# A change to a kernel

A Trainium2 kernel in raw Bass. Each change is traced through the code before it is run; then its result is given, and at the end why.

## The inputs

From the reference program:

~~~python
kernel_name = 'mk_seq_postln_d2_jaxref_r8_5dfd17'
~~~

The reference program's inputs, by name, type and shape:

~~~text
L0_attn_x: float32 [2, 1024, 128]
L0_attn_basis_q: float32 [32, 128]
L0_attn_phase_q: float32 [128, 32]
L0_attn_amp_q: float32 [128, 32]
L0_attn_basis_k: float32 [32, 128]
L0_attn_phase_k: float32 [128, 32]
L0_attn_amp_k: float32 [128, 32]
L0_attn_basis_v: float32 [32, 128]
L0_attn_phase_v: float32 [128, 32]
L0_attn_amp_v: float32 [128, 32]
L0_attn_basis_o: float32 [32, 128]
L0_attn_phase_o: float32 [128, 32]
L0_attn_amp_o: float32 [128, 32]
L0_ffn_router_w: float32 [128, 8]
L0_ffn_w1: float32 [8, 128, 512]
L0_ffn_b1: float32 [8, 512]
L0_ffn_w2: float32 [8, 512, 128]
L0_ffn_b2: float32 [8, 128]
L0_ffn_sw1: float32 [128, 512]
L0_ffn_sb1: float32 [512]
L0_ffn_sw2: float32 [512, 128]
L0_ffn_sb2: float32 [128]
L1_attn_W_in: float32 [128, 512]
L1_attn_conv_w: float32 [256, 1, 4]
L1_attn_conv_b: float32 [256]
L1_attn_W_x: float32 [256, 40]
L1_attn_W_dt: float32 [8, 256]
L1_attn_b_dt: float32 [256]
L1_attn_A_log: float32 [256, 16]
L1_attn_D: float32 [256]
L1_attn_W_out: float32 [256, 128]
L1_ffn_cn_w1: float32 [128, 128]
L1_ffn_cn_b1: float32 [128]
L1_ffn_cn_w2: float32 [128, 64]
L1_ffn_cn_b2: float32 [64]
L1_ffn_cn_w3: float32 [64, 32]
L1_ffn_cn_b3: float32 [32]
L1_ffn_cn_w4: float32 [32, 1]
L1_ffn_cn_b4: float32 [1]
L1_ffn_gc_w1: float32 [128, 64]
L1_ffn_gc_b1: float32 [64]
L1_ffn_gc_w2: float32 [64, 32]
L1_ffn_gc_b2: float32 [32]
L1_ffn_gc_w3: float32 [32, 1]
L1_ffn_gc_b3: float32 [1]
L1_ffn_adaptive_range: float32 [1]
~~~

## The kernel

This version passes the check below. Parts that the changes do not touch are left out, as marked.

~~~python
from contextlib import ExitStack
import concourse.bass as bass
from concourse import mybir
F32 = mybir.dt.float32
BF16 = mybir.dt.bfloat16
I32 = mybir.dt.int32
ALU = mybir.AluOpType
ACT = mybir.ActivationFunctionType
AX = mybir.AxisListType.X
P = 128
B, L, C = 2, 1024, 128
NTOK = B * L
NT = NTOK // P
CH = 512
NCH = NTOK // CH
HEADS, HD, HARM = 16, 8, 32
UNITS = B * HEADS
ROWS = 9 * HD
TOP = 8 * HD
UNIT_LOADED, TWIN_LOADED = 6 * 16, 4 * 16
ALL_UNITS = UNITS // 4 * UNIT_LOADED
KT = L // P
SCALE = HD ** -0.5
EPS = 1e-5
TWO_PI = 6.283185307179586
PI_HI = 6.28125
PI_MID = 0.0019350051879882812
PI_LO = TWO_PI - PI_HI - PI_MID
ROUND = 12582912.0
EXP, FF, CAP = 8, 512, 640
FT, ST = FF // P, CAP // P
SLOTS = EXP * CAP
SHARED_SCALE = 0.1
EXP_FLOOR = -87.3
GATE_EPS = 1.1920929e-07
DIN, ST_N, TAPS, RANK = 256, 16, 4, 8
DT = DIN // P
# ... lines 38 to 43 stand in the diff
ARENA = 33 * 1024
B1_ROW, SB1_ROW, CONVB_ROW, BDT_ROW, D_ROW, CNB1_ROW, BROWS = 0, 32, 36, 38, 40, 42, 43
NPROB = 4
ITEMS, T_AT = 17, 4
MAXT_READ = 16 + T_AT + 1
LAST_READ = 16 + ITEMS + ITEMS * (UNITS - 2) + 1
class Chain:
    def __init__(self, eng, sem):
        self.eng, self.sem, self.n = eng, sem, 0
    def __call__(self, ins):
        self.mark(ins)
        self.wait()
    def mark(self, ins):
        ins.then_inc(self.sem, 1)
        self.n += 1
        return ins
    def wait(self):
        self.eng.wait_ge(self.sem, self.n)
def build(nc, a, out):
    ctx = ExitStack()
    with ctx:
        def sb(name, shape, dt=F32):
            return ctx.enter_context(nc.sbuf_tensor(name, shape, dt))
        def sem(name):
            return ctx.enter_context(nc.semaphore(name))
        def dram(name, shape, dt=F32):
            return nc.dram_tensor(name, shape, dt, kind="Internal").ap()
        pair = [ctx.enter_context(nc.psum_tensor(f"pair{i}", [P, 2 * CH], F32)) for i in range(4)]
        bank = [pair[i // 2][:, (i % 2) * CH:(i % 2 + 1) * CH] for i in range(8)]
        ring_bank, pv_bank, st_pair = bank[0:3], bank[3], pair[2:4]
        q_parts_d = dram("q_parts_d", [UNITS, 3, HD, L], BF16)
        k_parts_d = dram("k_parts_d", [UNITS, HD, 3, L], BF16)
# ... lines 76 to 82 stand in the diff
        ident = sb("ident", [P, P])
        ident_b = sb("ident_b", [P, P], BF16)
        xnum = sb("xnum", [P, NT, C + 1])
        xres = xnum[:, :, 0:C]
        xT = sb("xT", [P, NTOK])
        wph = sb("wph", [P, 4, HARM])
        wam = sb("wam", [P, 4, HARM])
        wtmp = sb("wtmp", [P, 3, P])
        basis = sb("basis", [P, C])
        wcosT = sb("wcosT", [P, P])
        weff = sb("weff", [P, 4, C])
        expand = sb("expand", [P, B * 4, P])
        AR = sb("arena", [P, ARENA])
        used = [0]
        def ar(nfloat):
            at = used[0]
            used[0] += nfloat
            assert used[0] <= ARENA, used[0]
            return AR[:, at:at + nfloat]
        q_split = ar(3 * NTOK // 2).bitcast(BF16).rearrange("p (a n) -> p a n", a=3)
        k_split = ar(3 * NTOK // 2).bitcast(BF16).rearrange("p (a n) -> p a n", a=3)
        resid = ar(NTOK).rearrange("p (c n) -> p c n", c=4)
        vtok = ar(NT * HEADS * HD).rearrange("p (b h k d) -> p b h k d", b=B, h=HEADS, k=KT)
        qbuf = ar(4 * L // 2).bitcast(BF16).rearrange("p (s n) -> p s n", s=4)
        kbuf = ar(4 * L // 2).bitcast(BF16).rearrange("p (s n) -> p s n", s=4)
        q2 = ar(4 * L // 2).bitcast(BF16).rearrange("p (s n) -> p s n", s=4)
        k2 = ar(4 * CH // 2).bitcast(BF16).rearrange("p (s n) -> p s n", s=4)
        probs = ar(NPROB * L).rearrange("p (s n) -> p s n", s=NPROB)
        vst = ar(2 * KT * 32).rearrange("p (s k m) -> p s k m", s=2, k=KT)
        pvs = ar(2 * CH).rearrange("p (s n) -> p s n", s=2)
        mx = ar(2 * 16).rearrange("p (s t h) -> p s t h", s=2, t=KT)
        rowmax = ar(2 * 8).rearrange("p (s n) -> p s n", s=2)
        neg1 = ar(8)
# ... lines 116 to 129 left out
        xeT = ar(2 * CAP).rearrange("p (s n) -> p s n", s=2)
        hT = ar(FT * CAP).rearrange("p (f n) -> p f n", f=FT)
        yer = ar(2 * ST * C).rearrange("p (s t c) -> p s t c", s=2, t=ST)
        hsT = ar(2 * FT * CH).rearrange("p (s f n) -> p s f n", s=2, f=FT)
        sw1 = sb("sw1", [P, FF])
        sw2 = sb("sw2", [P, FT, C])
        sb2 = sb("sb2", [P, C])
        b2all = sb("b2all", [P, EXP, C])
        rw = sb("rw", [P, EXP])
        before = sb("before", [P, P], BF16)
        ones_b = sb("ones_b", [P, P], BF16)
        rank = sb("rank", [P, EXP, NT])
        first = sb("first", [P, EXP, NT])
        carry = sb("carry", [P, EXP * NT])
        spill = sb("spill", [P, NT])
        R = {n: sb("r_" + n, [P, EXP, NT]) for n in ("lg", "ls", "ex", "gates", "t1", "t2")}
        RW = {n: sb("rw_" + n, [P, 2, EXP, NT]) for n in ("mask", "incl", "pos", "keep", "t")}
        mask_b = sb("mask_b", [P, 2, EXP, NT], BF16)
        rt = sb("rt", [P, 6, NT])
        rt2 = sb("rt2", [P, 6, 2, NT])
        cap1 = sb("cap1", [P, EXP])
        slot_i = sb("slot_i", [P, 2, NT], I32)
        slot_n = sb("slot_n", [P, EXP, ST])
        second = sb("second", [P, EXP, ST])
        vacant = sb("vacant", [P, EXP, ST])
        number = sb("number", [P, 2, ST])
        vrow = sb("vrow", [P, ST])
        back_i = sb("back_i", [P, 2, ST], I32)
        used[0] = 0
        uu = ar(B * DT * L).rearrange("p (g n) -> p g n", g=B * DT)
        delta = ar(B * DT * L).rearrange("p (g n) -> p g n", g=B * DT)
        du = ar(B * DT * L).rearrange("p (g n) -> p g n", g=B * DT)
        gate = ar(B * DT * L).rearrange("p (g n) -> p g n", g=B * DT)
# ... lines 163 to 168 stand in the diff
        Bs = ar(HRING * L).rearrange("p (s n) -> p s n", s=HRING)
        used[0] = ring0
        sp_w = ar(4 * L).rearrange("p (s n) -> p s n", s=4)
        bc_r = ar(NTOK)
        bc_p2 = ar(NTOK // 2).bitcast(BF16)
        used[0] = ring0 + 2 * HRING * L
        b_rows = ar(NTOK)
        dA_pair, c_pair, y_pair = (pair[0], pair[2]), pair[1], pair[3]
        used[0] = 0
        m1 = ar(NTOK).rearrange("p (c n) -> p c n", c=NCH)
        m2 = ar(2 * CH).rearrange("p (g n) -> p g n", g=2)
        m3 = ar(CH)
        tf = ar(NTOK).rearrange("p (c n) -> p c n", c=NCH)
        tw_in = ar(NTOK).rearrange("p (c n) -> p c n", c=NCH)
        tw_s = ar(NTOK).rearrange("p (c n) -> p c n", c=NCH)
        base = ar(NTOK).rearrange("p (c n) -> p c n", c=NCH)
        prod = ar(NTOK).rearrange("p (c n) -> p c n", c=NCH)
        U_PAIR, GATE_PAIR, DELTA_PAIR, BC_PAIR = (0, 1, 0, 3), (2, 3, 2, 2), (0, 3, 2, 0), (1, 1)
        win = sb("win", [P, 2 * DIN])
        convw = sb("convw", [P, DT, TAPS])
        wx = sb("wx", [P, DT, RANK + 2 * ST_N])
        wx3 = sb("wx3", [P, DT, 104])
        wdt = sb("wdt", [P, DIN])
        alog = sb("alog", [P, DT, ST_N])
        wout = sb("wout", [P, DT, C])
        sel = sb("sel", [96, 2 * ST_N, P], BF16)
        cw1, cw2, cw3, cw4 = (sb(f"cw{j + 1}", [P, n]) for j, n in enumerate((P, P // 2, P // 4, 1)))
        cb2, cb3, cb4 = sb("cb2", [P, 1]), sb("cb3", [P, 1]), sb("cb4", [P, 1])
        gw = [sb(f"gw{j}", sh) for j, sh in ((1, [P, 64]), (2, [64, 32]), (3, [32, 1]))]
        gb1, gb2, gb3 = sb("gb1", [64, 1]), sb("gb2", [32, 1]), sb("gb3", [P, 1])
        w4b, gw3b = sb("w4b", [P, P]), sb("gw3b", [32, P])
        rng = sb("rng", [P, 1])
        sgn = sb("sgn", [P, 1])
# ... lines 202 to 206 left out
        def one(tile, g):
            return tile[:, bass.ds(g, 1), :].rearrange("p o n -> p (o n)")
        S = {}
        def s_(name):
            if name not in S:
                S[name] = sem(name)
            return S[name]
# ... lines 214 to 229 left out
        def _(sp):
# ... lines 231 to 234 left out
            for row, n, src in ((B1_ROW, 32, a["L0_ffn_b1"].rearrange("e (f p) -> (e f) p", p=P)),
# ... lines 236 to 240 left out
                sp.dma_start(brow[row:row + n, :], src).then_inc(s_("brow_loaded"), 16)
            sp.dma_start(sw1[:, :], a["L0_ffn_sw1"]).then_inc(s_("ffn_loaded"), 16)
            sp.dma_start(sw2[:, :, :], a["L0_ffn_sw2"].rearrange("(f p) c -> p f c", p=P)).then_inc(s_("ffn_loaded"), 16)
            sp.dma_start(sb2[:, :], bass.AP(tensor=a["L0_ffn_sb2"].tensor, offset=0, ap=[[0, P], [1, C]]))\
                .then_inc(s_("ffn_loaded"), 16)
            sp.dma_start(b2all[:, :, :], bass.AP(tensor=a["L0_ffn_b2"].tensor, offset=0, ap=[[0, P], [C, EXP], [1, C]]))\
# ... lines 247 to 249 left out
            for dst, src in ((win[:, :], a[m + "W_in"]),
                             (convw[:, :, :], bass.AP(tensor=a[m + "conv_w"].tensor, offset=0, ap=[[TAPS, P], [P * TAPS, DT], [1, TAPS]])),
# ... lines 252 to 255 left out
                sp.dma_start(dst, src).then_inc(s_("mixer_loaded"), 16)
            def column(t):
                return t.rearrange("(p o) -> p o", o=1)
            def everywhere(t):
                return bass.AP(tensor=t.tensor, offset=0, ap=[[0, P], [1, 1]])
            for dst, src in [(cw1[:, :], a[f + "cn_w1"]), (cw2[:, :], a[f + "cn_w2"])] + \
# ... lines 262 to 269 left out
                sp.dma_start(dst, src).then_inc(s_("net_loaded"), 16)
            def store_parts(b):
                sp.wait_ge(s_("split_done"), 4 * b + 2)
                for part in range(3):
                    sp.dma_start(bass.AP(tensor=q_parts_d.tensor, offset=(b * HEADS * 3 + part) * HD * L,
# ... lines 275 to 277 left out
                sp.dma_start(bass.AP(tensor=k_parts_d.tensor, offset=b * HEADS * HD * 3 * L, ap=[[3 * L, P], [1, 3 * L]]),
# ... lines 279 to 282 left out
            def load_unit(u, slot):
                for dst, parts, at, ap in (
# ... lines 285 to 290 left out
                    sp.dma_start(dst, bass.AP(tensor=parts.tensor, offset=u * HD * 3 * L + at, ap=ap))\
# ... lines 292 to 295 left out
            def load_heads(u, n, loaded):
                row, b = (u % HEADS) * HD, u // HEADS
                for par in range(2):
                    src = bass.AP(tensor=head_out_d.tensor, offset=(u * 2 + par) * (HD + 1) * L,
                                  ap=[[2 * (HD + 1) * L, n], [L, HD], [1, L]])
                    sp.dma_start(o_par[row:row + n * HD, par, b * L:(b + 1) * L], src).then_inc(s_(loaded), 16)
            def load_dens(b, loaded):
                for par in range(2):
                    src = bass.AP(tensor=head_out_d.tensor, offset=((b * HEADS * 2 + par) * (HD + 1) + HD) * L,
                                  ap=[[L // 4, 4], [2 * (HD + 1) * L, HEADS], [1, L // 4]])
                    sp.dma_start(den[64 * b:64 * b + 64, par, :], src).then_inc(s_(loaded), 16)
            def store_head(u, s, pars=range(2)):
                sp.wait_ge(s_("pv_copied"), u + 2)
                for par in pars:
                    for qh in range(2):
                        g = 2 * par + qh
                        dst = bass.AP(tensor=head_out_d.tensor, offset=((u * 2 + par) * (HD + 1)) * L + qh * CH,
# ... lines 313 to 351 left out
            load_dens(1, "den_loaded1")
            load_heads(UNITS - 4, 4, "o_loaded1")
            def load_weights(e, s):
                sp.dma_start(w1r[:, s, :], bass.AP(tensor=a["L0_ffn_w1"].tensor, offset=e * C * FF, ap=[[FF, C], [1, FF]]))\
                    .then_inc(s_(f"expert_loaded{s}"), 16)
                sp.dma_start(w2r[:, s, :, :], bass.AP(tensor=a["L0_ffn_w2"].tensor, offset=e * FF * C,
                                                      ap=[[C, P], [P * C, FT], [1, C]])).then_inc(s_(f"expert_loaded{s}"), 16)
            def load_slots(e, s):
                sp.dma_start(xer[:, s, :, :], bass.AP(tensor=slot_x_d.tensor, offset=e * CAP * (C + 1),
                                                      ap=[[C + 1, P], [P * (C + 1), ST], [1, C + 1]]))\
                    .then_inc(s_(f"slots_loaded{s}"), 16)
            sp.wait_ge(s_("onorm_ready"), 4)
            for e in range(2):
                load_weights(e, e)
            sp.wait_ge(s_("scattered"), 2 * NT * 16)
            for e in range(2):
                load_slots(e, e)
            def expert_io(i, s):
                e = 2 * i + s
                sp.wait_ge(s_("xeT_done"), e + 1)
                sp.wait_ge(s_("number_kept"), e + 1)
                load_slots(e + 2, s)
                sp.wait_ge(s_("ye_ready"), e + 2)
                load_weights(e + 2, s)
            with sp.Fori(0, EXP // 2 - 1) as i:
                for s in range(2):
                    expert_io(i, s)
            for s in range(2):
                sp.wait_ge(s_(f"ye_stored{s}"), EXP // 2 * ST * 16)
            for gi in range(4):
                for w in range(2):
                    sp.dma_start(picked[:, w, 4 * gi:4 * gi + 4, :],
                                 picked_d[w * NTOK + gi * CH:w * NTOK + (gi + 1) * CH, :].rearrange("(t p) c -> p t c", p=P))\
# ... lines 385 to 398 stand in the diff
                    sp.dma_start(tw_in[dst:dst + 64, 2 * h:2 * h + 2, :].rearrange("p c n -> p (c n)"),
                                 xT[src:src + 64, h * L:(h + 1) * L]).then_inc(s_(f"loaded{h}"), 16)
            for i in range(CYCLES):
                for h in range(B):
                    twist(i, h)
            for gi in range(4):
                sp.wait_ge(s_("x4_ready"), 4 * gi + 4)
                sp.dma_start(out[gi // 2, (gi % 2) * CH:(gi % 2 + 1) * CH, :].rearrange("(t p) c -> p t c", p=P),
                             xres[:, 4 * gi:4 * gi + 4, :]).then_inc(s_("out_stored"), 16)
            sp.wait_ge(s_("out_stored"), 4 * 16)
        @block.gpsimd
        def _(pool):
            g = nc.gpsimd
            ch = Chain(pool, s_("pool_chain"))
            ch(g.memset(ident[:], 0.0))
            g.affine_select(out=ident[:], in_=ident[:], compare_op=ALU.not_equal, fill=1.0, base=0,
                            pattern=[[-1, P]], channel_multiplier=1).then_inc(s_("ident_ready"), 1)
            ch(g.iota(xnum[:, :, C:C + 1].rearrange("p t o -> p (t o)"), pattern=[[P, NT]], base=1, channel_multiplier=1,
                      allow_small_or_imprecise_dtypes=True))
            pool.wait_ge(s_("args_ready"), 1)
            for buf in (qbuf, kbuf):
                ch.mark(g.memset(buf[64:96, :, :].bitcast(F32), 0.0))
            ch.wait()
            g.memset(kbuf[96:99, :, :], 1.0).then_inc(s_("qk_cleared"), 1)
            pool.wait_ge(s_("qk_cleared"), 1)
            ch(g.memset(ident_b[:], 0.0))
            ch(g.affine_select(out=ident_b[:], in_=ident_b[:], compare_op=ALU.not_equal, fill=1.0, base=0,
                               pattern=[[-1, P]], channel_multiplier=1))
            ch.mark(g.memset(neg1[:, :], -1.0))
            ch(g.memset(vst[:, :, :, :], 0.0))
            ch(g.memset(vst[:, :, :, HD:HD + 1], 1.0))
            def stage_v(u, s):
                src = vtok[:, :, :, :, :].rearrange("p b h k d -> p (b h) k d")
                return g.tensor_copy(vst[:, s, :, 0:HD], src[:, bass.ds(u, 1), :, :].rearrange("p o k d -> p (o k) d"))
            def load_twin(u, slot):
                for dst, parts, at, ap in (
# ... lines 435 to 438 left out
                    pool.dma_start(dst, bass.AP(tensor=parts.tensor, offset=u * HD * 3 * L + at, ap=ap))\
# ... lines 440 to 486 left out
            def clear_sel(q):
                ch(g.affine_select(out=sel[:], in_=sel[:], compare_op=ALU.not_equal, fill=1.0, base=-32 * q,
                                   pattern=[[-1, 2 * ST_N], [0, P]], channel_multiplier=1))
# ... lines 490 to 528 left out
            for w in range(2):
                pool.wait_ge(s_("slot_ready"), w + 1)
                for t in range(NT):
                    g.indirect_dma_start(out=slot_x_d[:, :], out_offset=bass.IndirectOffsetOnAxis(ap=slot_i[:, w, t:t + 1], axis=0),
                                         in_=xnum[:, t, :], in_offset=None).then_inc(s_("scattered"), 16)
            def scatter_y(s, k):
                g.indirect_dma_start(out=picked_d[:, :],
                                     out_offset=bass.IndirectOffsetOnAxis(ap=back_i[:, s, k:k + 1], axis=0),
# ... lines 537 to 539 left out
                pool.wait_ge(s_("ye_ready"), 2 * i + s + 2)
                pool.sem_inc(s_("pool_waited"), 1)
                for k in range(ST):
                    scatter_y(s, k)
                pool.wait_ge(s_(f"ye_stored{s}"), ST * 16 * (i + 1))
                pool.sem_inc(s_("ye_left"), 1)
            with pool.Fori(0, EXP // 2 - 1) as i:
                for s in range(2):
                    scatter_expert(i, s)
            scatter_expert(EXP // 2 - 1, 0)
            pool.wait_ge(s_("back_ready"), EXP + 1)
            for k in range(ST):
                pool.wait_ge(s_("ye_ready"), EXP + 1 + k)
                scatter_y(1, k)
            for gi in range(1, 4):
                pool.wait_ge(s_("first_scaled"), gi)
                ag = acc[:, 4 * gi:4 * gi + 4, :]
                g.tensor_tensor(ag, ag, picked[:, 0, 4 * gi:4 * gi + 4, :], ALU.add).then_inc(s_("first_added"), 1)
            pool.wait_ge(s_("mixer_loaded"), 6 * 16)
            for k in range(3):
                ch.mark(g.tensor_copy(wx3[:, :, 32 * k:32 * k + 32], wx[:, :, RANK:RANK + 2 * ST_N]))
            g.tensor_copy(wx3[:, :, 96:104], wx[:, :, 0:RANK]).then_inc(s_("wx3_ready"), 1)
            ch.wait()
            pool.wait_ge(s_("wx3_ready"), 1)
            def small_term(q):
                pool.wait_ge(s_("sp_ln"), q + 1)
                pool.wait_ge(s_("sp_c"), q + 1)
                g.tensor_tensor(sp_l[:, q, :], sp_l[:, q, :], du[:, q, :], ALU.subtract).then_inc(s_("sp_small"), 1)
            small_term(0)
            pool.wait_ge(s_("bc_ready"), B)
            def finish_delta(q):
                pool.wait_ge(s_("sp_small"), q + 1)
                g.tensor_tensor(delta[:, q, :], delta[:, q, :], sp_l[:, q, :], ALU.add).then_inc(s_("later_terms"), 1)
# ... lines 573 to 578 stand in the diff
            for k in range(SCANS):
                q, n = k // ST_N, k % ST_N
                if q > 0 and n == 0:
                    pool.wait_ge(s_("later_terms"), 2 * q)
                pool.wait_ge(s_(f"b_spread{k % HRING}"), 16 * (k // HRING + 1))
                if k >= HRING:
# ... lines 585 to 590 stand in the diff
                    finish_delta(q + 1)
                if q + 1 < B * DT and n == 8:
                    finish_du(q + 1)
        @block.scalar
        def _(act):
            sc = nc.scalar
            ch = Chain(act, s_("act_chain"))
            for b in range(B):
                act.dma_start(xres[:, b * 8:b * 8 + 8, :],
                              a["L0_attn_x"][b].rearrange("(t p) c -> p t c", p=P)).then_inc(s_("x_loaded"), 16)
            for j, n in enumerate("qkvo"):
                act.dma_start(basis[32 * j:32 * j + 32, :], a[f"L0_attn_basis_{n}"]).then_inc(s_("basis_loaded"), 16)
            act.wait_ge(s_("args_ready"), 1)
            sc.activation(wtmp[:, 1, :], wtmp[:, 0, :], ACT.Sin).then_inc(s_("sin_done"), 1)
            for c in range(0, NCH, 2):
                act.wait_ge(s_("xT_done"), c + 1)
                sc.copy(xT[:, c * CH:(c + 1) * CH], bank[c][:, :]).then_inc(s_("xT_copied_a"), 1)
            n = 0
            for b in range(B):
                for w, split in ((0, q_split), (1, k_split)):
                    for c in (2 * b, 2 * b + 1):
                        act.wait_ge(s_("qk_done"), n + 1)
                        sc.copy(split[:, 0, c * CH:(c + 1) * CH], bank[4 * w + c][:, :]).then_inc(s_("part1_done"), 1)
                        act.wait_ge(s_("resid_done"), n + 1)
                        sc.copy(split[:, 1, c * CH:(c + 1) * CH], resid[:, n % 4, :]).then_inc(s_("part2_done"), 1)
                        n += 1
            for c in range(NCH):
                act.wait_ge(s_("v_done"), c + 1)
                b, t0 = c // 2, 4 * (c % 2)
                sc.copy(vtok[:, b, :, t0:t0 + 4, :].rearrange("p h k d -> p k h d"),
                        bank[c][:, :].rearrange("p (k h d) -> p k h d", k=4, h=HEADS)).then_inc(s_("v_copied"), 1)
            act.wait_ge(s_("constants_ready"), 1)
            for k in range(4):
# ... lines 624 to 628 left out
            def exps(G, kt, w):
                act.wait_ge(s_("st_done"), G + 2)
                act.wait_ge(s_("probs_free"), G + 1)
                sc.activation(probs[:, kt % NPROB, :], st_pair[kt % 2][:, :], ACT.Exp, scale=SCALE)\
# ... lines 633 to 636 left out
            def unit(i, s, last):
# ... lines 638 to 644 left out
                sc.copy(pvs[:, s % 2, :], pv_bank).then_inc(s_("pv_copied"), 1)
                if last and s == 3:
                    act.wait_ge(s_("pv_copied"), UNITS + 1)
                    for qh in range(2):
                        dst = bass.AP(tensor=head_out_d.tensor, offset=(u * 2 + 1) * (HD + 1) * L + qh * CH,
# ... lines 650 to 656 left out
            for b in range(B):
                for gi in (2 * b, 2 * b + 1):
                    act.wait_ge(s_("ln_var"), gi + 1)
                    sc.activation(lnv[:, 4 * gi:4 * gi + 4, 1], lnv[:, 4 * gi:4 * gi + 4, 1], ACT.Sqrt).then_inc(s_("ln_sqrt"), 1)
                for c in (2 * b, 2 * b + 1):
                    act.wait_ge(s_("xT_done"), 1 * NCH + c + 1)
                    sc.copy(xT[:, c * CH:(c + 1) * CH], bank[c][:, :]).then_inc(s_("x_turned"), 1)
            act.wait_ge(s_("biasT_ready"), 1)
            act.wait_ge(s_("logits_shifted"), 1)
            sc.activation(R["ex"][:, :, :], R["ls"][:, :, :], ACT.Exp).then_inc(s_("gate_exp"), 1)
            for c in range(NCH):
                if c >= 2:
                    act.wait_ge(s_("shared_done"), c - 1)
                for f in range(FT):
                    act.wait_ge(s_("shared_up"), c * FT + f + 1)
                    sc.activation(hsT[:, c % 2, f, :], bank[f][:, :], ACT.Silu, bias=biasT[:, SB1_ROW + f:SB1_ROW + f + 1])\
                        .then_inc(s_("shared_act"), 1)
            def expert_act(i, s):
                e = 2 * i + s
                act.wait_ge(s_("ye_done"), e + 1)
                for f in range(FT):
                    act.wait_ge(s_("up_done"), FT * e + f + 1)
                    sc.activation(hT[:, f, :].rearrange("p (h n) -> p h n", h=2),
                                  pair[1 + f % 2][:, :].rearrange("p (h n) -> p h n", h=2)[:, :, 0:CAP // 2],
                                  ACT.Silu, bias=biasT[:, bass.ds(FT * e + f, 1)]).then_inc(s_("up_act"), 1)
            with act.Fori(0, EXP // 2) as i:
                for s in range(2):
                    expert_act(i, s)
            act.wait_ge(s_("mask_ready"), 3)
            for gi in range(1, 4):
                act.wait_ge(s_(f"picked{gi}"), 2 * 16)
                for tt in range(4 * gi, 4 * gi + 4):
                    ins = sc.activation(picked[:, 0, tt, :], picked[:, 0, tt, :], ACT.Identity, scale=rt2[:, 4, 0, tt:tt + 1])
                ins.then_inc(s_("first_scaled"), 1)
            def copy_x2T(c):
                act.wait_ge(s_("xT_done"), 2 * NCH + c + 1)
                sc.copy(xT[:, c * CH:(c + 1) * CH], bank[c][:, :]).then_inc(s_("x_turned"), 1)
            for gi in range(4):
                act.wait_ge(s_("ln_var"), 4 + gi + 1)
                sc.activation(lnv[:, 4 * gi:4 * gi + 4, 1], lnv[:, 4 * gi:4 * gi + 4, 1], ACT.Sqrt).then_inc(s_("ln_sqrt"), 1)
                if gi >= 2:
                    copy_x2T(gi - 2)
            def last_tap(q):
                d = q % DT
                act.wait_ge(s_("u_in_done"), q + 1)
                sc.activation(uu[:, q, :], pair[U_PAIR[q]][:, :], ACT.Identity, bias=biasT[:, CONVB_ROW + d:CONVB_ROW + d + 1],
                              scale=convw[:, d, TAPS - 1:TAPS]).then_inc(s_("last_tap"), 1)
            def silu_gate(q):
                act.wait_ge(s_("gate_done"), q + 1)
                sc.activation(gate[:, q, :], pair[GATE_PAIR[q]][:, :], ACT.Silu).then_inc(s_("gate_ready"), 1)
            def silu_u(q):
                act.wait_ge(s_("taps_done"), q + 1)
                sc.activation(uu[:, q, :], uu[:, q, :], ACT.Silu).then_inc(s_("u_ready"), 1)
            def bc_part1(b):
# ... lines 711 to 717 stand in the diff
                sl = slice(b * L, (b + 1) * L)
                sc.copy(bc_p2[0:96, sl], bc_r[0:96, sl]).then_inc(s_("bc_2"), 1)
            def exp_abs(q):
                act.wait_ge(s_("delta_done"), q + 1)
                bias = biasT[:, BDT_ROW + q % 2:BDT_ROW + q % 2 + 1]
                sc.activation(sp_l[:, q, :], pair[DELTA_PAIR[q]][:, :], ACT.Abs, bias=bias).then_inc(s_("sp_abs"), 1)
                act.wait_ge(s_("sp_abs"), q + 1)
                sc.activation(du[:, q, :], sp_l[:, q, :], ACT.Exp, scale=-1.0).then_inc(s_("sp_exp"), 1)
            last_tap(0)
            copy_x2T(2)
            copy_x2T(3)
            silu_gate(0)
            last_tap(1)
            silu_u(0)
            silu_gate(1)
            last_tap(2)
            silu_gate(2)
            silu_u(1)
            last_tap(3)
            silu_u(2)
            bc_part1(0)
            silu_gate(3)
            silu_u(3)
            bc_part2(0)
            act.wait_ge(s_("rate_step"), 1)
            sc.activation(alog[:, :, :], alog[:, :, :], ACT.Exp).then_inc(s_("rate_step"), 1)
            exp_abs(0)
            bc_part1(1)
            exp_abs(1)
            exp_abs(2)
            bc_part2(1)
            exp_abs(3)
            for q in range(B * DT):
                act.wait_ge(s_("sp_exp"), q + 1)
                act.wait_ge(s_("sp_w_ready"), q + 1)
                sc.activation(sp_l[:, q, :], sp_w[:, q, :], ACT.Ln).then_inc(s_("sp_ln"), 1)
            act.wait_ge(s_("rate_step"), 3)
            sc.activation(rt[:, 5, :], rt[:, 0, :], ACT.Exp)
            act.wait_ge(s_("sp_relu"), B * DT)
            for k in range(SCANS):
                q, n = k // ST_N, k % ST_N
                if q == 0 and n == 0:
                    act.wait_ge(s_("first_terms"), 1)
                if q > 0 and n == 0:
                    act.wait_ge(s_("later_terms"), 2 * q - 1)
                if k >= 2:
                    act.wait_ge(s_("h_ready"), k - 1)
                sc.activation(dA_pair[k % 2][:, :], delta[:, q, :], ACT.Exp, scale=alog[:, q % DT, n:n + 1])\
                    .then_inc(s_("dA_ready"), 1)
            def copy_x3T(c):
                act.wait_ge(s_("xT_done"), 3 * NCH + c + 1)
                sc.copy(xT[:, c * CH:(c + 1) * CH], bank[c][:, :]).then_inc(s_("state_ready"), 1)
            for gi in range(4):
                act.wait_ge(s_("ln_var"), 8 + gi + 1)
                sc.activation(lnv[:, 4 * gi:4 * gi + 4, 1], lnv[:, 4 * gi:4 * gi + 4, 1], ACT.Sqrt).then_inc(s_("ln_sqrt"), 1)
# ... lines 773 to 777 left out
            def global_act(n, dst, src, function, bias, scale=1.0):
                act.wait_ge(s_("global_mm"), n + 1)
                sc.activation(dst, src, function, bias=bias, scale=scale).then_inc(s_("global_act"), 1)
            def gelu1(i, h, k):
                act.wait_ge(s_(f"net_mm{h}"), NET_STEPS * i + k + 1)
                sc.activation(m1[:, 2 * h + k, :], bank[2 * h + k][:, :], ACT.Gelu, bias=biasT[:, CNB1_ROW:CNB1_ROW + 1])\
                    .then_inc(s_(f"net_act{h}"), 1)
            def gelu2(i, h):
                act.wait_ge(s_(f"net_mm{h}"), NET_STEPS * i + 3)
                sc.activation(m2[:, h, :], bank[4 + h][:, :], ACT.Gelu, bias=cb2[:, :]).then_inc(s_(f"net_act{h}"), 1)
            def gelu3(i, h):
                rows = slice(64 * h, 64 * h + 64)
                act.wait_ge(s_(f"net_mm{h}"), NET_STEPS * i + 4)
                sc.activation(m3[rows, :], bank[6][rows, :], ACT.Gelu, bias=cb3[rows, :]).then_inc(s_(f"net_act{h}"), 1)
            def tanh(i, h):
                for k in range(2):
                    act.wait_ge(s_(f"net_mm{h}"), NET_STEPS * i + 4 + k + 1)
                    act.wait_ge(s_("state_ready"), NCH * i + 2 * h + 2)
                    sc.activation(tf[:, 2 * h + k, :], bank[2 * h + k][:, :], ACT.Tanh, bias=cb4[:, :], scale=0.5)\
# ... lines 797 to 819 left out
            for gi in range(4):
                act.wait_ge(s_("ln_var"), 12 + gi + 1)
                sc.activation(lnv[:, 4 * gi:4 * gi + 4, 1], lnv[:, 4 * gi:4 * gi + 4, 1], ACT.Sqrt).then_inc(s_("ln_sqrt"), 1)
        @block.vector
        def _(dve):
# ... lines 825 to 881 left out
            def normalise(b, dens, spread_banks):
                rows, sl = slice(64 * b, 64 * b + 64), slice(b * L, (b + 1) * L)
# ... lines 884 to 887 left out
                ch(v.tensor_tensor(o_par[:, 0, sl], o_par[:, 0, sl], o_par[:, 1, sl], ALU.add))
# ... lines 889 to 933 left out
            def place(w):
# ... lines 935 to 950 left out
            place(0)
# ... lines 952 to 963 left out
            place(1)
# ... lines 965 to 989 left out
            def expert_out(e, s, i, last=False):
# ... lines 991 to 1005 left out
                v.tensor_tensor(yer[:, s, :, :], pair[3][:, 0:CAP].rearrange("p (t c) -> p t c", t=ST),
                                b2all[:, bass.ds(e, 1), :].to_broadcast([P, ST, C]), ALU.add).then_inc(s_("ye_ready"), 1)
# ... lines 1008 to 1044 left out
            def bc_rest(b):
                sl = slice(b * L, (b + 1) * L)
                dve.wait_ge(s_("bc_1"), 2 * b + 2)
                v.tensor_tensor(bc_r[0:96, sl], pair[BC_PAIR[b]][0:96, :], bc_parts[0:96, sl], ALU.subtract)\
                    .then_inc(s_("bc_rest"), 1)
            def bc_split(b):
                sl = slice(b * L, (b + 1) * L)
                dve.wait_ge(s_("bc_2"), b + 1)
                dve.wait_ge(s_("bc_rest"), b + 1)
                ch(v.tensor_copy(bc_parts[32:64, sl], bc_p2[32:64, sl]))
                v.tensor_tensor(bc_parts[64:96, sl], bc_r[64:96, sl], bc_p2[64:96, sl], ALU.subtract)\
                    .then_inc(s_("bc_ready"), 1)
            def log_terms(q):
                bias = biasT[:, BDT_ROW + q % 2:BDT_ROW + q % 2 + 1]
                dve.wait_ge(s_("sp_abs"), q + 1)
                v.tensor_scalar(delta[:, q, :], pair[DELTA_PAIR[q]][:, :], bias, 0.0, ALU.add, ALU.max)\
                    .then_inc(s_("sp_relu"), 1)
                dve.wait_ge(s_("sp_exp"), q + 1)
                v.tensor_scalar(sp_w[:, q, :], du[:, q, :], 1.0, None, ALU.add).then_inc(s_("sp_w_ready"), 1)
                dve.wait_ge(s_("sp_w_ready"), q + 1)
                v.scalar_tensor_tensor(du[:, q, :], sp_w[:, q, :], -1.0, du[:, q, :], ALU.add, ALU.subtract)\
                    .then_inc(s_("sp_c"), 1)
            for q in range(B * DT):
                other_taps(q)
            bc_rest(0)
            bc_split(0)
            log_terms(0)
            dve.wait_ge(s_("rate_step"), 2)
            v.tensor_scalar(alog[:, :, :], alog[:, :, :], -1.0, None, ALU.mult).then_inc(s_("rate_step"), 1)
            bc_rest(1)
            log_terms(1)
            log_terms(2)
            bc_split(1)
            log_terms(3)
            dve.wait_ge(s_("sp_relu"), B * DT)
            dve.wait_ge(s_("sp_small"), 1)
            v.tensor_tensor(delta[:, 0, :], delta[:, 0, :], sp_l[:, 0, :], ALU.add).then_inc(s_("first_terms"), 1)
            dve.wait_ge(s_("first_terms"), 1)
            v.tensor_tensor(du[:, 0, :], delta[:, 0, :], uu[:, 0, :], ALU.mult).then_inc(s_("first_terms"), 1)
            dve.wait_ge(s_("sp_ln"), B * DT)
            def scan(k):
# ... lines 1086 to 1097 stand in the diff
                d = q % DT
                dve.wait_ge(s_("y_added"), ST_N * (q + 1))
                v.scalar_tensor_tensor(uu[:, q, :], uu[:, q, :], biasT[:, D_ROW + d:D_ROW + d + 1], y_pair[:, :],
                                       ALU.mult, ALU.add).then_inc(s_("y_read"), 1)
                dve.wait_ge(s_("y_read"), q + 1)
                v.tensor_tensor(gate[:, q, :], gate[:, q, :], uu[:, q, :], ALU.mult).then_inc(s_("y_ready"), 1)
            scan(0)
# ... lines 1105 to 1111 stand in the diff
            dve.wait_ge(s_("net_loaded"), NET_LOADS * 16)
            ch.mark(v.tensor_copy(gw3b[:, :], gw[2][:, 0:1].to_broadcast([32, P])))
            ch.mark(v.tensor_copy(w4b[:, :], cw4[:, 0:1].to_broadcast([P, P])))
            ch(v.tensor_scalar(cb4[:, :], cb4[:, :], 0.5, None, ALU.mult))
            ch(v.tensor_scalar(gb3[:, :], gb3[:, :], 0.5, None, ALU.mult))
            for gi in range(4):
                dve.wait_ge(s_("mixer_out"), gi + 1)
                xg = xres[:, 4 * gi:4 * gi + 4, :]
                ch(v.tensor_tensor(xg, xg, bank[gi][:, :].rearrange("p (t c) -> p t c", t=4), ALU.add))
                ln_start(dve, v, ch, 4 * gi, 4)
                if gi > 0:
                    ln_end(dve, v, ch, 4 * gi - 4, 4, 8 + gi, "x3_ready")
            ln_end(dve, v, ch, 12, 4, 12, "x3_ready")
            for b in range(B):
                dve.wait_ge(s_("state_ready"), 2 * b + 2)
                ch(v.tensor_reduce(gmean[:, 0, b:b + 1], xT[:, b * L:(b + 1) * L], AX, ALU.add))
            v.tensor_scalar(gmean[:, 1, :], gmean[:, 0, :], 1.0 / L, None, ALU.mult).then_inc(s_("mean_ready"), 1)
            ch(v.tensor_scalar(c_in[:, 3, 0:1], rng[:, :], sgn[:, :], 0.3, ALU.mult, ALU.mult))
            dve.wait_ge(s_("global_act"), 3)
            ch(v.tensor_scalar(c_in[:, 0, :], gf[:, :], 0.7, None, ALU.mult))
            ch(v.tensor_scalar(c_in[:, 1, :], c_in[:, 0, :], rng[:, :], 0.1, ALU.mult, ALU.add))
            ch(v.tensor_scalar(c_in[:, 2, :], c_in[:, 1, :], sgn[:, :], None, ALU.mult))
            def half(tile, h):
                return tile[:, 2 * h:2 * h + 2, :].rearrange("p c n -> p (c n)")
            def steady(i, h):
                dve.wait_ge(s_(f"loaded{h}"), ALL_UNITS + 32 * (i + 1))
                dve.wait_ge(s_("state_ready"), NCH * i + 2 * h + 2)
                ch.mark(v.scalar_tensor_tensor(half(base, h), half(tw_in, h), c_in[:, 2, h:h + 1], xT[:, h * L:(h + 1) * L],
                                               ALU.mult, ALU.add))
            def update(i, h):
                for k in range(2):
                    c = 2 * h + k
                    dve.wait_ge(s_(f"net_act{h}"), NET_STEPS * i + 4 + k + 1)
# ... lines 1145 to 1168 left out
        def _(pe):
# ... lines 1170 to 1428 left out
            x2_T(2)
            x2_T(3)
            gate_in(0)
            pe.wait_ge(s_("x_turned"), NCH + 4)
            u_in(1)
            gate_in(1)
            pe.wait_ge(s_("taps_done"), 1)
            u_in(2)
            pe.wait_ge(s_("gate_ready"), 1)
            gate_in(2)
            pe.wait_ge(s_("gate_ready"), 2)
            u_in(3)
            pe.wait_ge(s_("wx3_ready"), 1)
            pe.wait_ge(s_("taps_done"), 2)
            bc(0)
            pe.wait_ge(s_("gate_ready"), 3)
            gate_in(3)
            pe.wait_ge(s_("taps_done"), 3)
            delta_in(0)
            pe.wait_ge(s_("bc_rest"), 1)
            bc(1)
            pe.wait_ge(s_("taps_done"), 4)
            delta_in(1)
            pe.wait_ge(s_("gate_ready"), 4)
            delta_in(2)
            pe.wait_ge(s_("sp_relu"), 1)
            delta_in(3)
            pe.wait_ge(s_("bc_ready"), B)
            pe.wait_ge(s_("sp_relu"), B * DT)
            def spread_c(k):
                at = k // (DT * ST_N) * L
                for h in range(2):
                    ins = t.matmul(c_pair[:, h * CH:(h + 1) * CH], sel[:, ST_N + k % ST_N, :],
# ... lines 1462 to 1484 stand in the diff
                        last = t.matmul(bank[c][:, k * P:(k + 1) * P], gate[:, DT * (c // 2) + d, at:at + P], wout[:, d, :],
                                        start=d == 0, stop=d == DT - 1)
                last.then_inc(s_("mixer_out"), 1)
            for c in range(NCH):
                pe.wait_ge(s_("x3_ready"), 4 * c + 4)
                for k in range(4):
                    last = t.transpose(bank[c][:, k * P:(k + 1) * P], xres[:, 4 * c + k, :], ident[:])
                last.then_inc(s_("xT_done"), 1)
            pe.wait_ge(s_("net_loaded"), NET_LOADS * 16)
            def global_layer(n, w, src, dst):
                if n:
                    pe.wait_ge(s_("global_act"), n)
                else:
                    pe.wait_ge(s_("mean_ready"), 1)
                t.matmul(dst, w, src, start=True, stop=True).then_inc(s_("global_mm"), 1)
            def layer1(i, h, k):
                c = 2 * h + k
                pe.wait_ge(s_("state_ready"), NCH * i + c + 1)
                t.matmul(bank[c][:, :], cw1[:, :], xT[:, c * CH:(c + 1) * CH], start=True, stop=True)\
                    .then_inc(s_(f"net_mm{h}"), 1)
            def layer2(i, h):
                for k in range(2):
                    pe.wait_ge(s_(f"net_act{h}"), NET_STEPS * i + k + 1)
                    last = t.matmul(bank[4 + h][64 * k:64 * k + 64, :], cw2[:, :], m1[:, 2 * h + k, :], start=True, stop=True)
                last.then_inc(s_(f"net_mm{h}"), 1)
            def layer3(i, h):
                pe.wait_ge(s_(f"net_act{h}"), NET_STEPS * i + 3)
                for k in range(2):
                    at = 32 * (2 * h + k)
                    last = t.matmul(bank[6][at:at + 32, :], cw3[64 * k:64 * k + 64, :], m2[64 * k:64 * k + 64, h, :],
                                    start=True, stop=True)
                last.then_inc(s_(f"net_mm{h}"), 1)
# ... lines 1517 to 1571 left out
~~~

## The check

Each version is built for the chip and then run in the instruction-level simulator with its race detector on. The run must end, and the outputs must be finite and agree with the reference within bounds. A version can fail by a data race, a semaphore race, a deadlock, NaN or inf, wrong values, a read of memory that it has not written, or a refusal by the build. The simulator fills memory that was never written with NaN and refuses most reads of bytes that still belong to an earlier tile.

## Change 1, to the kernel above

~~~diff
--- before.py
+++ after.py
@@ -38,6 +38,14 @@
 SCANS = B * DT * ST_N
 HRING = 4
 LOG_RATE_MAX = 80.0
+POOL_WEIGHED = [k for k in range(B * DT * ST_N) if k % 4 == 2 and (k % ST_N > 2 or k > SCANS - ST_N) and k < SCANS - 2]
+DVE_WEIGHED = [k for k in range(B * DT * ST_N) if k not in POOL_WEIGHED]
+def y_order():
+    order = list(range(SCANS))
+    for k in POOL_WEIGHED:
+        order[k], order[k + 1] = k + 1, k
+    return order
+Y_ORDER = y_order()
 CYCLES = 3
 NET_LOADS = 22
 NET_STEPS = 6
@@ -76,7 +84,7 @@
         head_out_d = dram("head_out_d", [UNITS, 2, HD + 1, L])
         slot_x_d = dram("slot_x_d", [SLOTS + NTOK, C + 1])
         picked_d = dram("picked_d", [2 * NTOK + SLOTS, C])
-        b_rows_d = dram("b_rows_d", [B, ST_N, L])
+        b_rows_d = dram("b_rows_d", [B, 2 * ST_N, L])
         brow = sb("brow", [BROWS, P])
         biasT = sb("biasT", [P, BROWS])
         zero = sb("zero", [P, SLOTS // P // 4 * (C + 1)])
@@ -163,6 +171,7 @@
         bc_parts = ar(NTOK // 2).bitcast(BF16)
         low = xT[:, :]
         sp_l = ar(4 * L).rearrange("p (s n) -> p s n", s=4)
+        Cs = sp_l[:, 0, :]
         ring0 = used[0]
         hh = ar(HRING * L).rearrange("p (s n) -> p s n", s=HRING)
         dBu = ar(HRING * L).rearrange("p (s n) -> p s n", s=HRING)
@@ -385,14 +394,22 @@
                         .then_inc(s_(f"picked{gi}"), 16)
             for b in range(B):
                 sp.wait_ge(s_("bc_1"), 2 * b + 1)
-                sp.dma_start(b_rows_d[b], b_rows[0:ST_N, b * L:(b + 1) * L]).then_inc(s_("b_rows_stored"), 16)
+                sp.dma_start(b_rows_d[b], b_rows[0:2 * ST_N, b * L:(b + 1) * L]).then_inc(s_("b_rows_stored"), 16)
+            def row_at(k, first_row):
+                return (k // (DT * ST_N) * 2 * ST_N + first_row + k % ST_N) * L
             sp.wait_ge(s_("b_rows_stored"), B * 16)
             for k in range(SCANS):
                 if k >= HRING:
                     sp.wait_ge(s_("dBu_ready"), k - HRING + 1)
-                b, n = k // (DT * ST_N), k % ST_N
-                sp.dma_start(Bs[:, k % HRING, :], bass.AP(tensor=b_rows_d.tensor, offset=(b * ST_N + n) * L, ap=[[0, P], [1, L]]))\
+                sp.dma_start(Bs[:, k % HRING, :], bass.AP(tensor=b_rows_d.tensor, offset=row_at(k, 0), ap=[[0, P], [1, L]]))\
                     .then_inc(s_(f"b_spread{k % HRING}"), 16)
+                if k - 2 in POOL_WEIGHED:
+                    m = POOL_WEIGHED.index(k - 2)
+                    sp.wait_ge(s_("first_terms"), 1)
+                    if m > 0:
+                        sp.wait_ge(s_("hp_ready"), m)
+                    sp.dma_start(Cs[:, :], bass.AP(tensor=b_rows_d.tensor, offset=row_at(k - 2, ST_N), ap=[[0, P], [1, L]]))\
+                        .then_inc(s_("c_spread"), 16)
             def twist(i, h):
                 sp.wait_ge(s_("state_ready"), NCH * i + 2 * h + 2)
                 for dst, src in ((0, 64), (64, 0)):
@@ -573,6 +590,11 @@
             def finish_du(q):
                 pool.wait_ge(s_("later_terms"), 2 * q - 1)
                 g.tensor_tensor(du[:, q, :], delta[:, q, :], uu[:, q, :], ALU.mult).then_inc(s_("later_terms"), 1)
+            def weigh(k):
+                m = POOL_WEIGHED.index(k)
+                pool.wait_ge(s_("c_spread"), 16 * (m + 1))
+                pool.wait_ge(s_("h_ready"), k + 1)
+                g.tensor_tensor(hh[:, k % HRING, :], hh[:, k % HRING, :], Cs[:, :], ALU.mult).then_inc(s_("hp_ready"), 1)
             pool.wait_ge(s_("first_terms"), 2)
             pool.wait_ge(s_("sp_relu"), B * DT)
             pool.wait_ge(s_("u_ready"), B * DT)
@@ -585,6 +607,8 @@
                     pool.wait_ge(s_("h_ready"), k - HRING + 1)
                 g.tensor_tensor(dBu[:, k % HRING, :], du[:, q, :], Bs[:, k % HRING, :], ALU.mult)\
                     .then_inc(s_("dBu_ready"), 1)
+                if k - 2 in POOL_WEIGHED:
+                    weigh(k - 2)
                 if q + 1 < B * DT and n == 3:
                     small_term(q + 1)
                 if q + 1 < B * DT and n == 5:
@@ -711,7 +735,7 @@
                 act.wait_ge(s_("bc_done"), b + 1)
                 sl, src = slice(b * L, (b + 1) * L), pair[BC_PAIR[b]]
                 sc.copy(low[96:96 + RANK, sl], src[96:96 + RANK, :]).then_inc(s_("low_ready"), 1)
-                sc.copy(b_rows[0:ST_N, sl], src[0:ST_N, :]).then_inc(s_("bc_1"), 1)
+                sc.copy(b_rows[0:2 * ST_N, sl], src[0:2 * ST_N, :]).then_inc(s_("bc_1"), 1)
                 sc.copy(bc_parts[0:96, sl], src[0:96, :]).then_inc(s_("bc_1"), 1)
             def bc_part2(b):
                 act.wait_ge(s_("bc_rest"), b + 1)
@@ -1086,12 +1110,12 @@
                 dve.wait_ge(s_("dA_ready"), k + 1)
                 dve.wait_ge(s_("dBu_ready"), k + 1)
                 if k >= HRING:
-                    dve.wait_ge(s_("y_added"), k - HRING + 1)
+                    dve.wait_ge(s_("y_added"), Y_ORDER.index(k - HRING) + 1)
                 v.tensor_tensor_scan(hh[:, k % HRING, :], dA_pair[k % 2][:, :], dBu[:, k % HRING, :], 0.0, ALU.mult, ALU.add)\
                     .then_inc(s_("h_ready"), 1)
             def weigh(k):
                 dve.wait_ge(s_("h_ready"), k + 1)
-                dve.wait_ge(s_("c_ready"), k + 1)
+                dve.wait_ge(s_("c_ready"), DVE_WEIGHED.index(k) + 1)
                 v.tensor_tensor(hh[:, k % HRING, :], hh[:, k % HRING, :], c_pair[:, :], ALU.mult)\
                     .then_inc(s_("hc_ready"), 1)
             def finish_y(q):
@@ -1105,7 +1129,8 @@
             for k in range(SCANS):
                 if k + 1 < SCANS:
                     scan(k + 1)
-                weigh(k)
+                if k not in POOL_WEIGHED:
+                    weigh(k)
                 if k >= ST_N and k % ST_N == 1:
                     finish_y(k // ST_N - 1)
             finish_y(B * DT - 1)
@@ -1462,23 +1487,27 @@
                                    bc_parts[0:96, at + h * CH:at + (h + 1) * CH], start=True, stop=True)
                 ins.then_inc(s_("c_ready"), 1)
             def add_y(k):
-                n = k % ST_N
-                if n == 0 and k > 0:
+                place = Y_ORDER.index(k) % ST_N
+                if place == 0 and k > 0:
                     pe.wait_ge(s_("y_read"), k // ST_N)
                 for h in range(2):
                     ins = t.matmul(y_pair[:, h * CH:(h + 1) * CH], ident[:], hh[:, k % HRING, h * CH:(h + 1) * CH],
-                                   start=n == 0, stop=n == ST_N - 1)
+                                   start=place == 0, stop=place == ST_N - 1)
                 ins.then_inc(s_("y_added"), 1)
             spread_c(0)
-            for k in range(SCANS):
-                pe.wait_ge(s_("hc_ready"), k + 1)
-                if k + 1 < SCANS:
-                    spread_c(k + 1)
+            for k in Y_ORDER:
+                if k in POOL_WEIGHED:
+                    pe.wait_ge(s_("hp_ready"), POOL_WEIGHED.index(k) + 1)
+                else:
+                    j = DVE_WEIGHED.index(k) + 1
+                    pe.wait_ge(s_("hc_ready"), j)
+                    if j < len(DVE_WEIGHED):
+                        spread_c(DVE_WEIGHED[j])
                 add_y(k)
             for c in range(NCH):
                 pe.wait_ge(s_("y_ready"), DT * (c // 2) + DT)
                 pe.wait_ge(s_("h_ready"), SCANS)
-                pe.wait_ge(s_("hc_ready"), SCANS)
+                pe.wait_ge(s_("hc_ready"), len(DVE_WEIGHED))
                 for k in range(4):
                     at = (c % 2) * CH + k * P
                     for d in range(DT):
~~~

### Trace

1. Hunks in diff order.
   - Module constants: POOL_WEIGHED, DVE_WEIGHED and Y_ORDER, from SCANS.
   - b_rows_d grows to [B, 32, L].
   - Cs becomes a name for sp_l[:, 0, :].
   - SP: stores 32 rows per batch, adds row_at, and adds a DMA into Cs counted on c_spread, gated by first_terms and hp_ready.
   - Pool: new weigh(k), hh times Cs in place, raising hp_ready.
   - The Pool loop calls weigh(k - 2) after dBu.
   - ACT copies b_rows 0:32.
   - DVE: the scan's y_added wait goes through Y_ORDER, the c_ready wait goes through DVE_WEIGHED, and weigh is skipped for Pool's k.
   - PE: add_y uses the place in Y_ORDER; the loop follows Y_ORDER; the final hc_ready count changes.

2. Lists. SCANS = 2·2·16 = 64. The filter `k % 4 == 2 and (k % ST_N > 2 or k > SCANS - ST_N) and k < SCANS - 2` gives 6, 10, 14, 22, 26, 30, 38, 42, 46, 50, 54, 58: 12 items. The values 2, 18 and 34 fall out, and so does 62. DVE_WEIGHED has 52 items. Y_ORDER swaps each such k with k+1: ..., 5, 7, 6, 8, 9, 11, 10, ..., 13, 15, 14, 16. The largest swap inside a group is 14/15, so no swap crosses a group of 16, and places 0 are k = 0, 16, 32, 48.

3. DRAM rows. `row_at(k, first_row)` is (b·32 + first_row + n)·L, matching b_rows_d[b] with 32 rows. Are rows 16 to 31 really C? `wx3[:, :, 32 * k:32 * k + 32]` copies wx columns RANK to RANK + 32, and spread_c selects `sel[:, ST_N + k % ST_N, :]` from the same row order, so C is at 16 + n. ACT writes b_rows 0:32 before bc_1 reaches 2b+1, and SP waits for it. The read back follows `sp.wait_ge(s_("b_rows_stored"), B * 16)`, which covers both stores in full. The addresses hold.

4. Does b_rows collide with anything on its new rows? ring0 is 16384 + 1024 + 4096 = 21504 floats; b_rows starts at 29696, which is Bs slots 0 and 1. hh (21504 to 25600) and dBu (25600 to 29696) end before it. Bs is written only after b_rows_stored reaches 32. Bs ends at 33792, exactly ARENA, as before. sp_w and bc_r lie lower. It closes.

5. Cs over sp_l[:, 0, :]. Who uses those bytes last? ACT writes Abs and then Ln; Pool's small_term(0) waits sp_ln 1 and subtracts in place, raising sp_small; DVE waits sp_small 1, reads it for delta 0 and raises first_terms. SP waits `first_terms` 1 before the first Cs DMA. small_term and finish_delta for q = 1 to 3 touch other slices. The region 17408 to 21504 is also above the later m1..prod layout, which ends at 3584 + 5·2048 = 13824. It closes.

6. Cs reuse and c_spread. The first DMA is at SP k = 8 (for 6), the second at k = 12 after hp_ready 1, the third at k = 16 after hp_ready 2, the last at k = 60 after hp_ready 11. Pool waits 16(m+1). Can two Cs DMAs be in flight and fill the count early, as the Trainium skill (DMA: Bandwidth & Descriptors) warns for a shared semaphore? hp_ready m comes from a multiply that had waited for the whole of DMA m-1, so only one is ever in flight. The count is exact, and the overwrite follows Pool's completed read.

7. hh sharing among DVE, Pool and PE, first trip k = 6, slot 2. Scan 6 raises h_ready to 7; Pool waits `h_ready` k + 1 = 7, multiplies and raises hp_ready to 1; PE waits hp_ready 1 before add_y(6). Scan 10 rewrites slot 2 after y_added `Y_ORDER.index(6) + 1` = 8, which add_y(6) is. Scan 11 waits index(7) + 1 = 7. Every add_y comes off PE in Y_ORDER, and the TensorE page states that matmuls complete in program order, so the counts name the intended adds. The scan starts from 0.0 and does not read the preceding hh slot, so Pool's in-place change cannot alter another scan.

8. c_pair. spread_c(0), then at k = 5, j = 6 waits hc_ready 6 and spreads DVE_WEIGHED[6] = 7; DVE's weigh(7) waits c_ready 7. At k = 7, j = 7 waits hc_ready 7 and spreads 8. Each refill follows the completed read. At k = 63, j = 52, with no further spread: 52 spreads, 52 hc_ready increments, and the tail waits for 52. It closes.

9. Is there a cycle on the first trip? DVE at loop 9 runs scan(10), needing y_added 8, thus hp_ready 1. Pool does weigh(6) at its k = 8 after dBu(8), which needs h_ready 5 and Bs(8); Bs(8) needs dBu_ready 5. weigh(6) needs h_ready 7, and scan 6 needs dBu_ready 7, issued earlier, and y_added 3. The Cs DMA follows Bs(8) on SP and needs nothing later. PE needs hc_ready 7 first: DVE's weigh(7) is at loop 7, before scan(10). No cycle.

10. Group boundary. DVE at loop 17: scan(18) waits index(14) + 1 = 16. add_y(14) needs hp_ready 3, from Pool k = 16, which needs later_terms 2 (raised by Pool's own finish calls at n = 5 and 8), h_ready 15 and Cs after hp_ready 2. PE then at 16 waits hc_ready, spreads 17, and holds add_y(16) for y_read 1. DVE's weigh(17) has its c, then finish_y(0) has y_added 16 and raises y_read. It frees.

11. Late trip, k = 50. finish_y(2) runs at DVE loop 49, so add_y(48) proceeds. Scan 54 at loop 53 waits y_added 52, which is add_y(50): hp_ready 10 from Pool k = 52, needing h_ready 51 and a Cs DMA behind hp_ready 9 (weigh(46), Pool k = 48). Last: weigh(58) at Pool k = 60, read by PE after 59; scan 62 waits index(58) + 1 = 60. finish_y(3) needs y_added 64, and all 64 adds occur. No cycle.

12. PSUM accumulation. `start=place == 0` is k = 0, 16, 32, 48; `stop` falls on k = 14, 30, 46, 63. Each half of y_pair is its own bank, and y_read guards the restart. Changing the addition order costs only rounding; C on Pool is the fp32 value itself.

13. Operand legality. Pool multiplies SBUF by SBUF in fp32, with no PSUM operand. ACT copies from PSUM to SBUF on 32 partitions from 0. Pool's consecutive instructions do not feed each other: weigh reads a DVE result and a DMA result, both waited for.

14. Name `m` in the SP function: it is used earlier as a string prefix in `a[m + "W_in"]`, and its binding stands in left-out lines. If it is bound inside this function, the later rebinding is harmless, because the printed uses run before the scan loop. The binding is unseen, so a small doubt remains.

15. Weighing. The riskiest new access is the in-place Pool multiply of hh between scan and add_y, closed by `dve.wait_ge(s_("y_added"), Y_ORDER.index(k - HRING) + 1)` together with the hp_ready wait on PE. Reuse of Cs is closed by `sp.wait_ge(s_("hp_ready"), m)`. No fault was found, and the forecast is a pass.

Verdict before the run: it passes the check (chance of passing: 90 in 100).

### Result

The version passed the check.

## Why change 1 passed

A near version deadlocked:

~~~text
DeadlockException: Deadlock detected!
simulate(): machine quiescent with 27 timeline(s) still parked — deadlock:
  core 0 I-2480: parked on SemWait { wait: SyncWait { sync_type: semaphore, id: 198, ant_name: Some("ln_var"), wait_mode: sem_ge_imm, wait_value: Some(9), wait_reg: None }, receive_overhead_ns: 8 }
  core 0 I-4819: parked on SemWait { wait: SyncWait { sync_type: semaphore, id: 250, ant_name: Some("y_added"), wait_mode: sem_ge_imm, wait_value: Some(64), wait_reg: None }, receive_overhead_ns: 7 }
[cut]
~~~

From that version to this one:

~~~diff
--- before.py
+++ after.py
@@ -39,5 +39,5 @@
 HRING = 4
 LOG_RATE_MAX = 80.0
-POOL_WEIGHED = [k for k in range(B * DT * ST_N) if k % 4 == 2 and k // ST_N * ST_N + 2 != k or k == SCANS - 14]
+POOL_WEIGHED = [k for k in range(B * DT * ST_N) if k % 4 == 2 and (k % ST_N > 2 or k > SCANS - ST_N) and k < SCANS - 2]
 DVE_WEIGHED = [k for k in range(B * DT * ST_N) if k not in POOL_WEIGHED]
 def y_order():
~~~

Pool weighs with a lag of two: `if k - 2 in POOL_WEIGHED: weigh(k - 2)` inside `for k in range(SCANS)`, and SP loads Cs under the same test. With SCANS = 64 the last k served is 61, so a listed 62 would never be weighed. The term `k < SCANS - 2` keeps 62 out. The last listed k is then 58, weighed at Pool k = 60; all 12 multiplies happen and `hp_ready` reaches 12.

In the near version the first clause lets 62 in, giving 13 items. DVE skips 62, Pool and SP never reach k = 64, and Y_ORDER ends 63, 62. PE adds 63, then waits for `hp_ready` 13 while it stays at 12. `y_added` stops at 63.

The message agrees: `y_added` at 64 is the wait `ST_N * (q + 1)` of `finish_y(3)`, and `ln_var` at 9 is ACT's `8 + gi + 1` for gi = 0, downstream of it. PE's own park is not in the printed part of the message, so that link is read from the code.

The deciding rule comes from the code: each listed k must be produced by a loop trip that exists. The message confirms that `y_added` never reaches 64; the `hp_ready` wait itself is not printed.

On a chip. No chip run of this version is shown, and a pass in the simulator leaves that open.

The trace in hindsight. Step 11 decided it: `weigh(58) at Pool k = 60` and `all 64 adds occur` show that every listed k has its producer, with step 2 noting that 62 falls out. It did not say that the two-trip lag is what makes 62 impossible. Steps 6 to 10 close the reuse of Cs, hh and c_pair; their counts recompute. Step 14 rested on a left-out binding of `m`; the pass shows that the rebinding does no harm in the build or the run.

To carry over. When work for item k is issued in a later trip of the same loop, check that the last items chosen still have such a trip, and that the consumer's final semaphore count equals the increments really issued.
